# A change to a kernel

A Trainium2 kernel in raw Bass. Each change is traced through the code before it is run; then its result is given, and at the end why.

## The inputs

From the reference program:

~~~python
kernel_name = 'mk_decoder_preln_d1_seqx_r4_e7ee21'
~~~

The reference program's inputs, by name, type and shape:

~~~text
x: float32 [4, 1024, 256]
ctx_1024: float32 [4, 77, 256]
mask_BxSxS2_ik0: int32 [4, 1024, 77]
L0_attn_qkv_w: float32 [768, 256]
L0_attn_qkv_b: float32 [768]
L0_attn_out_w: float32 [256, 256]
L0_attn_out_b: float32 [256]
L0_xattn_Wq: float32 [256, 256]
L0_xattn_bq: float32 [256]
L0_xattn_Wk: float32 [256, 256]
L0_xattn_bk: float32 [256]
L0_xattn_Wv: float32 [256, 256]
L0_xattn_bv: float32 [256]
L0_xattn_Wo: float32 [256, 256]
L0_xattn_bo: float32 [256]
L0_ffn_index_b: int32 [512]
L0_ffn_index_t: int32 [512]
L0_ffn_sw1: float32 [128, 256]
L0_ffn_sb1: float32 [128]
L0_ffn_sw2: float32 [128, 256]
L0_ffn_sb2: float32 [128]
L0_ffn_sw3: float32 [256, 128]
L0_ffn_sb3: float32 [256]
L0_ffn_s_ln_g: float32 [128]
L0_ffn_s_ln_b: float32 [128]
L0_ffn_sg_w: float32 [1, 256]
L0_ffn_sg_b: float32 [1]
L0_ffn_eg_w: float32 [8, 256]
L0_ffn_eg_b: float32 [8]
L0_ffn_exp_bias: float32 [8]
L0_ffn_ew1: float32 [8, 128, 256]
L0_ffn_eb1: float32 [8, 128]
L0_ffn_ew2: float32 [8, 128, 256]
L0_ffn_eb2: float32 [8, 128]
L0_ffn_ew3: float32 [8, 256, 128]
L0_ffn_eb3: float32 [8, 256]
L0_ffn_sel_ln_g: float32 [128]
L0_ffn_sel_ln_b: float32 [128]
~~~

## The kernel

This version passes the check below. Parts that the changes do not touch are left out, as marked.

~~~python
from collections import namedtuple
from contextlib import ExitStack
import concourse.bass as bass
from concourse import mybir
F32 = mybir.dt.float32
BF16 = mybir.dt.bfloat16
I32 = mybir.dt.int32
U32 = mybir.dt.uint32
ALU = mybir.AluOpType
ACT = mybir.ActivationFunctionType
P = 128
NB, S, D = 4, 1024, 256
TPB = S // P
NT = NB * TPB
# ... lines 15 to 28 left out
GT = 4
NG = NT // GT
GW = GT * P
AHEAD = 8
# ... lines 33 to 36 left out
UNITS = (tuple(("F", g) for g in range(6)) + (("G", 0),) + tuple(("F", g) for g in range(6, NG - 1))
         + (("F", NG - 1),) + tuple(("M", k) for k in range(NMG)))
NU = len(UNITS)
AT = {u: n for n, u in enumerate(UNITS)}
GATHERED = AT[("G", 0)]
FIRST_M = AT[("M", 0)]
# ... lines 43 to 46 left out
def wait(eng, sem, value):
    if value > 0:
        eng.wait_ge(sem, value)
def decoder_block(nc, A):
    ctx = ExitStack()
    with ctx:
        def sb(name, shape, dt=F32):
            return ctx.enter_context(nc.sbuf_tensor(name, shape, dt))
        def sem(name):
            return ctx.enter_context(nc.semaphore(name))
        ident = sb("ident", [P, P])
# ... lines 58 to 64 left out
        mean128 = sb("mean128", [P, P])
# ... lines 66 to 80 left out
        w_3 = sb("w_3", [P, D])
        b_3 = sb("b_3", [P, D])
        ln_g = sb("ln_g", [P, 2])
        ln_b = sb("ln_b", [P, 2])
        lnb_wide = sb("lnb_wide", [P, P])
        w_3c = sb("w_3c", [P, D])
        y_bias = sb("y_bias", [P, D])
# ... lines 88 to 106 left out
        mv_first = sb("mv_first", [P, AHEAD + 1, 2])
        first_stats = sb("first_stats", [P, AHEAD + 1, 6])
        ve_first = sb("ve_first", [P, AHEAD + 1])
        nm_first = sb("nm_first", [P, AHEAD + 1])
        r_first = sb("r_first", [P, AHEAD + 1])
        nr_first = sb("nr_first", [P, AHEAD + 1])
        neg_many = sb("neg_many", [P, AHEAD + 1])
# ... lines 114 to 155 left out
        w_xk, w_xq, w_xv, w_xo = (prep_[:, n * CH * D:(n + 1) * CH * D].rearrange("p (c n) -> p c n", c=CH)
# ... lines 157 to 217 left out
        pair_max = sb("pair_max", [P, MT])
        pair_d = sb("pair_d", [P, MT, 2])
        pair_e = sb("pair_e", [P, MT, 2])
        pair_sum = sb("pair_sum", [P, MT])
        pair_r = sb("pair_r", [P, MT])
        mix = sb("mix", [P, MT, 2])
        g_zstats = sb("g_zstats", [P, MT, 6])
# ... lines 225 to 233 stand in the diff
        rden_in = [sem(f"rden_in{j}") for j in range(GT)]
        mask_in = [sem(f"mask_in{g}") for g in range(2)]
        rows_stored = [sem(f"rows_stored{g}") for g in range(NG)]
        out_stored = sem("out_stored")
        (t1_done, qk_done, v_done, s_done, ktr_done, st_done, t2_done, sc_done, num_done, den_done, ptr_done,
         out_done, px_done, prep_pe, t3_done, x1_done, x12_done, ztr_done, y_done) = (
            sem(f"pe_{n}") for n in ("t1", "qk", "v", "s", "ktr", "st", "t2", "xscore", "num", "den", "ptr",
                                     "out", "px", "prep", "t3", "x1", "x12", "ztr", "y"))
        (s_copied, h1_ready, h1t_ready, ktok_ready, qpar_ready, h2t_ready, exp_done, pt_ready, prep_act,
          h3_ready, h3t_ready, hx_ready, th_ready) = (
            sem(f"act_{n}") for n in ("s", "h1", "h1t", "ktok", "qpar", "h2t", "exp", "pt", "prep",
                                      "h3", "h3t", "hx", "th"))
        (x1_ready, x2_ready, stat_done, mv_ready, s_masked, qk_ready, qkc_ready, ksum_ready, state_ready,
         v_ready, max_done, nmx_ready, attn_ready, den_ready, rden_ready, rsum_done, xmask_ready, prep_dve,
         init_dve, first_stat, mv_first_ready, u_ready, z_ready, zstat_done, zmv_ready, out_ready) = (
            sem(f"dve_{n}") for n in ("x1", "x2", "stat", "mv", "s_masked", "qk", "qkc", "ksum", "state",
                                      "v", "max", "nmx", "attn", "den", "rden", "rsum", "xmask", "prep",
                                      "init", "first_stat", "mv_first", "u", "z", "zstat", "zmv", "out"))
        (init_pool, s_pooled, ve_ready, rr_ready, nr_ready, h2_ready, x_biased, xbias_ready,
         first_chain, zve_ready, zr_ready, x2_biased, wide_ready) = (
            sem(f"pool_{n}") for n in ("init", "s", "ve", "rr", "nr", "h2", "x_biased", "xbias",
                                       "first", "zve", "zr", "x2_biased", "wide"))
        logit_pe, rank_pe, mxa_done, mztr_done = (
            sem(f"pe_g_{n}") for n in ("logit", "rank", "mxa", "mztr"))
        elog_done, mth_ready, mzt_ready, pair_exp, hg_scaled = (
            sem(f"act_g_{n}") for n in ("elog", "mth", "mzt", "pair", "hg"))
        (idx_ready, cols_ready, g_stat, g_agg, logit_ready, gate_chain, onehot_ready, pair_ready,
         rank_read, slot_ready, block_ready, mu_ready, mz_ready, mstat_done, mzmv_ready, mzn_ready, ys_ready, gsh_ready,
         ga_ready, meta_ready, token_ready) = (
            sem(f"dve_g_{n}") for n in ("idx", "cols", "stat", "agg", "logit", "gate", "onehot", "pair",
                                        "rank_read", "slot", "block", "mu", "mz", "mstat", "mzmv", "mzn", "ys", "gsh",
                                        "ga", "meta", "token"))
        h3_pooled, g_ve, g_nr, hg_ready, mve_ready, mr_ready = (
            sem(f"pool_g_{n}") for n in ("h3", "ve", "nr", "hg", "mve", "mr"))
        zeroed, placed = sem("zeroed"), sem("placed")
        hs_loaded = [sem(f"hs_loaded{k}") for k in range(NMG)]
        gathered = sem("gathered")
        emptied, based = sem("emptied"), sem("based")
        base_loaded = [sem(f"base_loaded{k}") for k in range(NMG)]
        scattered = sem("scattered")
        x_v = A["x"].rearrange("(g j p) d -> g p j d", p=P, j=GT)
        mask_v = A["mask"].rearrange("(g j p) k -> g p j k", p=P, j=NT // 2)
        out_v = A["out"].rearrange("(g j p) d -> g p j d", p=P, j=GT)
        rows = A["rows"].rearrange("n (a d) -> (n a) d", a=2)[0:NT * P, :]
        rows_v = rows.rearrange("(t p) d -> t p d", p=P)
        rows_2 = A["rows"].rearrange("n (a d) -> (n a) d", a=2)
# ... lines 280 to 282 left out
        to_base = A["rows"].rearrange("n d -> (n d)")[0:n_base * BW].rearrange("(n d) -> n d", d=BW)
# ... lines 284 to 293 left out
        def kind(n):
            return UNITS[n][0] if 0 <= n < NU else ""
# ... lines 296 to 311 left out
        def parts(n):
            return ((0, 2), (2, size(n))) if n == NU - 1 else ((0, size(n)),)
# ... lines 314 to 320 left out
        def _(sp):
            def load(dst, src, done):
                sp.dma_start(dst, src).then_inc(done, 16)
            def wide(name, n=P):
                return A[name].partition_broadcast(n)
            def chunks(name):
                return A[name].rearrange("(c p) n -> p c n", p=P)
# ... lines 328 to 335 stand in the diff
            load(b_qk[:, :], A["b_qk"], b_qkv_in)
            load(b_v[:, :], wide("b_v"), b_qkv_in)
            load(x[:, GT:2 * GT, :], x_v[1], x_in[1])
            load(w_xo, chunks("w_xo"), w_xo_in)
            load(b_xo[:, :], wide("b_xo", KX), w_xo_in)
            load(x[:, 2 * GT:3 * GT, :], x_v[2], x_in[2])
            load(w_12[:, :, :], chunks("w_12"), w_ffn_in)
            for c in range(2):
                load(b_12[:, c:c + 1], A["b_12"].rearrange("(c p o) -> c p o", p=P, o=1)[c], w_ffn_in)
            load(w_3[:, :], A["w_3"], w_ffn_in)
            load(b_3[:, :], wide("b_3"), w_ffn_in)
            load(ln_g[:, :], A["ln_g"], w_ffn_in)
            load(ln_b[:, :], A["ln_b"], w_ffn_in)
            for g in range(3, NG):
                load(x[:, g * GT:(g + 1) * GT, :], x_v[g], x_in[g])
# ... lines 351 to 359 left out
            sp.wait_ge(x1_ready, 1)
            load(we_12[:, :, :, :], A["we_12"].rearrange("e (c p) n -> p e c n", p=P), w_moe_in)
            load(we_3[:, :, :], A["we_3"].rearrange("e p n -> p e n"), w_moe_in)
            sp.wait_ge(init_pool, 1)
            for part in range(3):
                rows_of = slice(32 * part, 32 * part + NE)
                load(be[rows_of, 0:2 * HF], A["be_12"], w_moe_in)
                load(be[rows_of, 2 * HF:2 * HF + D], A["be_3"], w_moe_in)
            load(w_gate[:, :, :], chunks("w_gate"), w_moe_in)
            load(b_gate[:, :], wide("b_gate"), w_moe_in)
            load(b_pick[:, :], wide("b_pick"), w_moe_in)
            load(idx_b[:, :], A["idx_b"], w_moe_in)
            load(idx_t[:, :], A["idx_t"], w_moe_in)
            load(hs_v, empty[:, 0:D].unsqueeze(1).to_broadcast([P, NBLK, D]), zeroed)
            for t in range(NT):
                if t % GT == 1 and t // GT + 1 < NG:
                    spread(t // GT + 1)
                if t == 2 * TPB:
                    load(base_v, empty[:, :].unsqueeze(1).to_broadcast([P, NBLK, BW]), emptied)
                sp.wait_ge(x2_ready, t + 1)
                sp.dma_start(rows_v[t], x[:, t, :]).then_inc(rows_stored[t // GT], 16)
            def store_out(g):
                for lo, hi in ((0, GT),) if g < NG - 1 else ((0, 2), (2, GT)):
# ... lines 383 to 388 left out
            for n, (what, k) in enumerate(UNITS):
# ... lines 390 to 394 left out
                if n == FIRST_M - 1:
# ... lines 396 to 400 left out
            sp.wait_ge(out_stored, 16 * (NG + 1))
            sp.wait_ge(scattered, 16 * NBLK)
        @block.tensor
        def _(pe):
            def transpose(dst, src):
                return pe.transpose(dst, src, ident[:, :])
# ... lines 407 to 424 left out
            def scores(t):
                slot = (t // GT) % 2
                wait(pe, qk_ready, 4 * (t // GT) + 2)
# ... lines 428 to 430 left out
                for ch in range(CH):
                    for r in range(RG):
                        rows = slice(32 * r, 32 * r + 32)
                        both = sbank[r][:, 2 * ch * P:2 * (ch + 1) * P].rearrange("p (s n) -> p s n", s=2)
# ... lines 435 to 437 left out
            def denominators(g):
# ... lines 439 to 442 left out
                for ch in range(CH):
                    for j in range(GT):
                        mm = pe.matmul(bank[2][32 * j:32 * j + 32, D:D + P], to_heads[:, ch, :],
                                       qkc(g % 2, ch)[:, tok(j)], start=(ch == 0), stop=(ch == CH - 1),
                                       skip_group_check=True)
                mm.then_inc(den_done, 1)
            def from_state(t):
                slot = (t // GT) % 2
                wait(pe, h1t_ready, min(t + 1 + AHEAD + 1, NT))
                wait(pe, x2_ready, t - 2)
                wait(pe, wide_ready, updates(t))
                for ch in range(CH):
                    pe.matmul(bank[3][:, ch * P:(ch + 1) * P],
                              state_wide[:, (t - 1) % 2, ch, :, :].rearrange("p r e -> p (r e)"),
                              qall(slot, ch)[:, tok(t)], start=(ch == 0), stop=False, skip_group_check=True)
            def numerators(t):
                wait(pe, h1t_ready, min(t + 1 + AHEAD + 1, NT))
# ... lines 460 to 464 left out
                for ch in range(CH):
                    for par in range(2):
                        for r in range(RG):
                            head = HC * ch + 2 * r + par
                            v_of = vp[:, t % 3, head // 2, 32 * par:32 * par + 32]
                            mm = pe.matmul(bank[3][32 * r:32 * r + 32, ch * P:(ch + 1) * P], v_of,
                                           s_t[:, r, 2 * ch + par, :], start=(first and ch + par == 0),
                                           stop=(ch + par == 2), skip_group_check=True)
                mm.then_inc(num_done, 1)
            def step(pe, i):
                K, M, B, F, V = i, i - 1, i - 3, i + AHEAD, i + 1
# ... lines 476 to 482 left out
                if is_tile(K):
                    wait(pe, qk_ready, 4 * (K // GT) + 2)
# ... lines 485 to 490 left out
                if g < NG:
                    wait(pe, x1_ready, i - 1)
# ... lines 493 to 505 left out
                                       start=(ch == 0), stop=(ch == CH - 1))
                    mm.then_inc(sc_done, 1)
                if is_tile(V):
                    wait(pe, ktok_ready, K + 1)
                    values(V)
                if i > NT:
# ... lines 512 to 517 stand in the diff
                    wait(pe, ktok_ready, K + 1)
                    wait(pe, x2_ready, i - 3)
                    wait(pe, h1t_ready, min(i + AHEAD + 1, NT))
                    wait(pe, v_ready, K + 1)
                    for ch in range(CH):
                        for r in range(RG):
                            col = D + ch * 2 * HD
                            v_of = vp[:, K % 3, RG * ch + r, :].rearrange("p (q e) -> p q e", q=4)[:, 0:4:3, :]
                            mm = pe.matmul(bank[3][32 * r:32 * r + 32, col:col + 2 * HD],
                                           k_tok[:, K % 2, ch * P + 32 * r:ch * P + 32 * r + 32], v_of,
                                           start=True, stop=True, skip_group_check=True)
                    mm.then_inc(st_done, 1)
                if is_tile(K) and K % GT == 0:
# ... lines 531 to 537 stand in the diff
                    wait(pe, exp_done, B + 1)
                    transpose(bank[1][0:KX, 0:P], prob[:, B % 2, :]).then_inc(ptr_done, 1)
                if i >= NT:
                    to_features(pe, i - NT)
# ... lines 542 to 547 stand in the diff
                    mm.then_inc(out_done, 1)
                if is_tile(B):
                    wait(pe, pt_ready, B + 1)
                    if is_tile(M):
                        wait(pe, attn_ready, M + 1)
                    if is_tile(K):
                        wait(pe, state_ready, 2 * updates(K + 1))
                    pe.matmul(bank[3][:, 0:D], prob_t[:, B % 2, :], w_value[0:KX, B // TPB, :], start=True, stop=True)\
                        .then_inc(px_done, 1)
                if i >= NT:
                    z_features(pe, i - NT - 2)
                    y_products(pe, i - NT - 2)
            def context(pe, n, fo):
                mm = None
                w = (w_xk, w_xv)[n]
                for ec in range(CH):
                    mm = pe.matmul(sbank[2 * n + fo][:, 0:NB * KX], w[:, ec, fo * P:(fo + 1) * P],
# ... lines 565 to 570 stand in the diff
                                   xk_t[:, fc, :], start=(fc == 0), stop=(fc == CH - 1))
                mm.then_inc(prep_pe, 1)
            def score_bias(pe):
                pe.wait_ge(qk_ready, 4)
                pe.wait_ge(prep_dve, 1)
                for fc in range(CH):
                    mm = pe.matmul(sbank[2][:, 0:NB * KX], bq_wide[:, fc, :], xk_t[:, fc, :],
                                   start=(fc == 0), stop=(fc == CH - 1))
                mm.then_inc(prep_pe, 1)
            def value_tables(pe, pr):
                pe.wait_ge(w_xo_in, 16 * 2)
                pe.wait_ge(prep_act, 6)
                for i in range(2):
                    bt = 2 * pr + i
                    for fc in range(CH):
                        mm = pe.matmul(sbank[3 - 3 * pr][0:KX, i * D:(i + 1) * D], xv_t[:, fc, bt * KX:(bt + 1) * KX],
                                       w_xo[:, fc, :], start=(fc == 0), stop=(fc == CH - 1))
# ... lines 588 to 595 stand in the diff
                    return
                k = UNITS[n][1]
                wait(pe, h3t_ready, 2 * n)
                if kind(n) == "F":
                    wait(pe, s_masked, on_dve(NT))
                    wait(pe, s_copied, on_act(NT))
                    wait(pe, h3_ready, 2 * (k + 1))
# ... lines 603 to 608 left out
                for ch in range(CH):
                    for j in range(size(n)):
# ... lines 611 to 616 left out
                        mm = transpose(sbank[ch][:, j * P:(j + 1) * P], src)
                mm.then_inc(t3_done, 1)
            def gate_products(pe, n, half, expert=None, load_expert=None):
                if not 0 <= n < NU:
                    return
                if half == 0:
# ... lines 623 to 626 left out
                if is_dense(n):
                    for ch in range(CH):
                        mm = pe.matmul(sbank[2 + half][:, :], w_12[:, ch, half * HF:(half + 1) * HF], h3t[:, n % 2, ch, :],
                                       start=(ch == 0), stop=(ch == CH - 1))
                        if ch == CH - 1:
                            mm.then_inc((x1_done, x12_done)[half], 1)
                        if load_expert and half:
                            load_expert()
                else:
                    k = UNITS[n][1]
                    for j in range(2 * half, min(2 * half + 2, size(n))):
                        b = GT * k + j
                        dst = sbank[2 + half][:, (j % 2) * D:(j % 2 + 1) * D]
# ... lines 640 to 646 left out
                    mm.then_inc((mxa_done, x12_done)[half], 1)
                    if half == 1:
                        load_expert()
            def z_features(pe, n):
                if is_dense(n):
                    wait(pe, x1_ready, NT)
                    wait(pe, z_ready, dense(n) + 1)
                    wait(pe, zmv_ready, GT * dense(n))
                    wait(pe, mzt_ready, ahead(n, "M"))
                    for j in range(GT):
                        mm = transpose(bank[0][:, j * P:(j + 1) * P], z_t[:, n % 2, j * P:(j + 1) * P])
                    mm.then_inc(ztr_done, 1)
                if is_moe(n):
                    k = UNITS[n][1]
                    wait(pe, zmv_ready, GT * dense(n))
                    wait(pe, mzt_ready, k)
                    for lo, hi in parts(n):
                        for j in range(lo, hi):
                            wait(pe, mzn_ready, GT * k + j + 1)
                            mm = transpose(bank[part_bank(n, lo)][:, j * P:(j + 1) * P], m_z[:, j, :])
                        mm.then_inc(mztr_done, 1)
            def y_products(pe, n, expert=None, load_expert=None):
                if not 0 <= n < NU:
                    return
                if is_dense(n):
                    wait(pe, x1_ready, NT)
                    wait(pe, den_ready, NG)
# ... lines 674 to 678 left out
                for j in range(size(n)):
                    if is_moe(n) and j % 2 == 0:
                        wait(pe, ys_ready, GT * UNITS[n][1] - 2 + j)
                    if is_dense(n):
                        w = w_3c[:, :]
# ... lines 684 to 695 left out
            def route_logits(pe):
                n = GATHERED
                pe.wait_ge(w_moe_in, 16 * 13)
# ... lines 699 to 705 left out
            def route_ranks(pe):
# ... lines 707 to 710 left out
                pe.matmul(bank[3][:, 0:MT * NE], causal16[:, :], flat16, start=True, stop=False, skip_group_check=True)
                for m in range(MT - 1):
                    later = onehot16[:, m:m + 1, :].to_broadcast([P, MT - 1 - m, NE])
                    pe.matmul(bank[3][:, (m + 1) * NE:MT * NE], ones16[:, :], later, start=False, stop=False,
                              skip_group_check=True)
                for m in range(MT):
                    mm = pe.matmul(bank[3][:, MT * NE:(MT + 1) * NE], ones16[:, :], onehot16[:, m, :], start=False,
                                   stop=(m == MT - 1), skip_group_check=True)
                mm.then_inc(rank_pe, 1)
            pe.wait_ge(ones_set, 1)
            for n in range(14):
                pe.matmul(sbank[3][:, :], ones16[:, :], ones16[:, 0:1].to_broadcast([P, 512]), start=True, stop=True)
# ... lines 723 to 732 stand in the diff
                if t % 2:
                    score_table(pe, t // 2)
            pe.wait_ge(w_qk_in, 16 * 2)
            for blk in range(4):
                wait(pe, prep_act, (5, 6, 6, 6)[blk])
                qk_block(0, blk, sbank[blk])
            pe.wait_ge(b_qkv_in, 16 * 3)
            values(0)
            for t in range(GT, AHEAD - 2):
                wait(pe, h1t_ready, t - 1)
                tr_h1(t, bank[2 + t % 2])
            score_bias(pe)
            for t in range(AHEAD - 2, AHEAD):
# ... lines 746 to 752 stand in the diff
            for i in range(NT + 4):
                step(pe, i)
            expert = []
            def load_expert():
                b = len(expert)
# ... lines 758 to 768 stand in the diff
                if q == GATHERED:
                    route_ranks(pe)
                y_products(pe, q - 1, expert, load_expert if q == FIRST_M - 1 else None)
                if q == FIRST_M - 1:
                    to_features(pe, q + 1)
                if q == GATHERED - 1:
                    route_logits(pe)
        @block.scalar
        def _(act):
# ... lines 778 to 789 left out
            def parities(g, ch):
                for par in range(2):
                    wait(act, qk_ready, 4 * g + 3 + ch)
# ... lines 793 to 795 left out
            def step(act, i):
                K, M, B, F = i, i - 1, i - 3, i + AHEAD
                g, blk = i // GT + 1, i % GT
                if is_tile(M):
                    for r in range(on_act(M + 1) - on_act(M)):
                        wait(act, s_done, M + 1)
                        wait(act, num_done, M)
                        copy(flat(s_t[:, r, :, :]), sbank[r][:, :]).then_inc(s_copied, 1)
# ... lines 804 to 809 left out
                if is_tile(F):
                    if i == 0:
                        act.wait_ge(first_chain, 16)
                        norm_h1(F, nr_first[:, AHEAD:AHEAD + 1], r_first[:, AHEAD:AHEAD + 1])
# ... lines 814 to 824 left out
                if g < NG and blk >= 2:
# ... lines 826 to 839 left out
            def evict_context(n, fo):
                dst, i = ((xk_t, 1), (xv_t, 2))[n]
                act.wait_ge(prep_pe, 2 * n + fo + 1)
                act.activation(dst[:, fo, :], sbank[2 * n + fo][:, 0:NB * KX], ACT.Identity,
                               bias=b_xqkv[:, i, fo:fo + 1]).then_inc(prep_act, 1)
            def evict_table(eo):
                act.wait_ge(prep_pe, 5 + eo)
                copy(w_score[:, eo, :], sbank[eo][:, 0:NB * KX]).then_inc(prep_act, 1)
# ... lines 848 to 866 left out
            def evict_features(n):
                if 0 <= n < NU:
                    for ch in range(CH):
                        wait(act, t3_done, n + 1)
                        wait(act, x12_done, n - 1)
                        copy(h3t[:, n % 2, ch, 0:P * size(n)], sbank[ch][:, 0:P * size(n)]).then_inc(h3t_ready, 1)
            def gates(n, half):
                if is_dense(n):
                    if half == 0:
# ... lines 876 to 878 left out
                        act.activation(hx, sbank[2][:, :], ACT.Identity, bias=hb_1[:, 0:1], scale=0.5)\
# ... lines 880 to 882 left out
                elif is_moe(n):
                    k = UNITS[n][1]
                    own = slice(2 * half, min(2 * half + 2, size(n)))
                    if half == 0:
# ... lines 887 to 889 left out
                    wait(act, mu_ready, 2 * k + half - 1)
                    x1 = sbank[2 + half][:, :].rearrange("p (b s n) -> p b s n", b=2, s=2)[:, 0:own.stop - own.start, 0, :]
                    act.activation(m_th[:, own, :], x1, ACT.Tanh, scale=0.5).then_inc(mth_ready, 1)
            def evict_z(n):
                if is_moe(n):
                    wait(act, y_done, rows_ahead(n - 1))
                    for p, (lo, hi) in enumerate(parts(n)):
# ... lines 897 to 903 stand in the diff
            act.dma_start(parity[:, :], A["parity"]).then_inc(consts_in, 16)
            act.dma_start(own_wide[:, :], A["own_head"]).then_inc(consts_in, 16)
            act.dma_start(iota8[:, :], A["iota8"]).then_inc(consts_in, 16)
            act.dma_start(w_out[:, :, :], A["w_out"].rearrange("(c p) n -> p c n", p=P)).then_inc(consts_in, 16)
            act.dma_start(b_out[:, :], A["b_out"].partition_broadcast(P)).then_inc(consts_in, 16)
            act.wait_ge(w_xk_in, 16 * 3)
            for fo in range(CH):
# ... lines 911 to 918 left out
            for t in range(GT, AHEAD):
# ... lines 920 to 923 left out
                if t == AHEAD - 1:
                    act.wait_ge(prep_pe, 7)
                    copy(c_score[:, :], sbank[2][:, 0:NB * KX]).then_inc(prep_act, 1)
            evict_h1(AHEAD - 1, bank[2 + (AHEAD - 1) % 2])
            act.wait_ge(consts_in, 16 * 6)
            for ch in range(CH):
                parities(0, ch)
            for i in range(NT + 4):
# ... lines 932 to 944 stand in the diff
                    act.wait_ge(logit_ready, 1)
                    act.activation(e_log[:, :, :], logit[:, :, :], ACT.Exp, scale=-1.0).then_inc(elog_done, 1)
        @block.vector
        def _(dve):
            def heads(t):
                return t.rearrange("p (a s e) -> p a s e", s=2, e=HD)
            def qk_evict(n, src):
# ... lines 952 to 957 left out
                dve.tensor_scalar(dst, src[:, :], b_qk[:, cb:cb + 1], EPS, ALU.add, ALU.max).then_inc(qk_ready, 1)
# ... lines 959 to 963 left out
            def sum_keys(g, ch):
                wait(dve, qk_ready, 4 * g + ch + 1)
# ... lines 966 to 970 left out
            def by_queries(g, ch):
                wait(dve, qk_ready, 4 * g + 3 + ch)
# ... lines 973 to 990 left out
            def mask_scores(t, lo=0, hi=RG):
                own = range(on_act(t + 1) - on_act(t), RG)
                for r in own[lo:hi]:
                    wait(dve, s_done, t + 1)
                    wait(dve, num_done, t)
                    dve.tensor_tensor(s_t[:, r, :, :], sbank[r][:, :].rearrange("p (s q) -> p s q", s=4),
                                      causal[:, :].unsqueeze(1).to_broadcast([P, 4, P]), ALU.mult)\
                        .then_inc(s_masked, 1)
            def step(dve, i):
                K, M, X1, B, X2, V, L = i, i - 1, i - 2, i - 3, i - 4, i + 1, i + AHEAD + 1
# ... lines 1001 to 1003 left out
                if is_tile(X1):
                    wait(dve, out_done, X1 + 1)
                    wait(dve, x_biased, X1 + 1)
                    dve.tensor_tensor(x[:, X1, :], bank[0][:, 0:D], x[:, X1, :], ALU.add).then_inc(x1_ready, 1)
# ... lines 1008 to 1020 left out
                for k, t in norms:
                    if k == 0:
                        wait(dve, x_in[t // GT], 16)
                    elif k == 1:
                        wait(dve, x1_ready, t + 1)
# ... lines 1026 to 1036 left out
                if g < NG:
# ... lines 1038 to 1042 left out
                if i % GT == 0 and i // GT < NG:
# ... lines 1044 to 1050 left out
                    dve.wait_ge(init_pool, 1)
                    dve.wait_ge(sc_done, B + 1)
                    wait(dve, exp_done, B - 1)
                    dve.wait_ge(xbias_ready, B // GT + 1)
                    dve.tensor_tensor_reduce(sc[:, B % 2, :], bank[1][:, 0:KX], xbias[:, (B // GT) % 2, B % GT, :], 1.0, -LOW,
                                             ALU.add, ALU.max, mx[:, B % 2:B % 2 + 1]).then_inc(max_done, 1)
                if is_tile(B):
# ... lines 1058 to 1063 stand in the diff
                    if i % GT == 3:
                        by_queries(g, 0)
                if is_tile(M):
                    wait(dve, num_done, M + 1)
                    dve.wait_ge(rden_in[M % GT], 16 * CH * (M // GT + 1))
                    if is_tile(K):
                        wait(dve, st_done, updates(K + 1))
# ... lines 1071 to 1078 left out
                if g < NG and i % GT == 3:
# ... lines 1080 to 1085 left out
                if i >= NT:
                    if i == NT + 1:
                        expert_constants()
                    y_evict(i - NT - 3)
                    gated(i - NT - 1)
            def prep(dve):
                dve.wait_ge(w_ffn_in, 16 * 7)
                dve.tensor_copy(lnb_wide[:, :], ln_b[:, 0:1].to_broadcast([P, P])).then_inc(prep_dve, 1)
                dve.tensor_scalar(hb_1[:, :], b_12[:, 0:1], 0.5, None, ALU.mult)
                dve.tensor_scalar(w_3c[:, :], w_3[:, :], ln_g[:, 0:1], None, ALU.mult).then_inc(prep_dve, 1)
                dve.wait_ge(w_xo_in, 16 * 2)
                for pr in range(2):
                    dve.wait_ge(prep_pe, 8 + pr)
                    for i in range(2):
# ... lines 1100 to 1108 stand in the diff
                if is_moe(n) and lo == 0:
                    k = UNITS[n][1]
                    b = blocks_of(k)
                    dve.wait_ge(base_loaded[k], 16)
                    dve.tensor_copy(token_u[:, b.start:b.stop], res[:, b.start:b.stop, D + 1]).then_inc(token_ready, 1)
                for j in range(lo, min(hi, size(n))):
                    y = bank[1 + j // 2][:, (j % 2) * D:(j % 2 + 1) * D]
                    wait(dve, y_done, rows_ahead(n) + min(j + 2 - j % 2, size(n)))
                    if is_dense(n):
                        wait(dve, zr_ready, dense(n) + 1)
                        rstd = z_r[:, dense(n) % 2, j:j + 1]
                    if kind(n) == "F":
                        t = GT * UNITS[n][1] + j
                        wait(dve, x2_biased, UNITS[n][1] + 1)
                        dve.scalar_tensor_tensor(out=x[:, t, :], in0=y, scalar=rstd, in1=x[:, t, :],
                                                 op0=ALU.mult, op1=ALU.add).then_inc(out_ready, 1)
                    elif kind(n) == "G":
                        dve.scalar_tensor_tensor(out=g_sh[:, j, :], in0=y, scalar=rstd, in1=y_bias[:, :],
                                                 op0=ALU.mult, op1=ALU.add).then_inc(gsh_ready, 1)
                    else:
                        b = GT * UNITS[n][1] + j
                        dve.scalar_tensor_tensor(out=res[:, b, 0:D], in0=y, scalar=res[:, b, D:D + 1], in1=res[:, b, 0:D],
                                                 op0=ALU.mult, op1=ALU.add).then_inc(ys_ready, 1)
            def gated(n):
                if is_dense(n):
# ... lines 1134 to 1140 left out
                    dve.scalar_tensor_tensor(out=z_t[:, n % 2, :], in0=sbank[3][:, :], scalar=b_12[:, 1:2], in1=hx,
                                             op0=ALU.add, op1=ALU.mult).then_inc(z_ready, 1)
                elif is_moe(n):
                    k = UNITS[n][1]
                    for half in range(2):
                        own = slice(2 * half, min(2 * half + 2, size(n)))
                        x12 = sbank[2 + half][:, :].rearrange("p (b s n) -> p b s n", b=2, s=2)[:, 0:own.stop - own.start]
                        dve.wait_ge(mth_ready, 2 * k + half + 1)
                        wait(dve, mz_ready, 2 * k + half - 1)
                        dve.scalar_tensor_tensor(out=m_u[:, own, :], in0=m_th[:, own, :], scalar=1.0,
                                                 in1=x12[:, :, 0, :], op0=ALU.add, op1=ALU.mult).then_inc(mu_ready, 1)
                        dve.wait_ge(mu_ready, 2 * k + half + 1)
# ... lines 1153 to 1164 left out
            def normalize_blocks(n):
                if is_moe(n):
                    k = UNITS[n][1]
                    for j, b in enumerate(blocks_of(k)):
                        dve.wait_ge(mr_ready, k + 1)
                        dve.wait_ge(mzmv_ready, b + 1)
                        dve.tensor_scalar(m_z[:, j, :], m_z[:, j, :], g_zmv[:, j, 0:1], m_r[:, k, j:j + 1],
                                          ALU.subtract, ALU.mult).then_inc(mzn_ready, 1)
# ... lines 1173 to 1183 left out
            def expert_constants():
                dve.wait_ge(w_moe_in, 16 * 13)
                dve.scalar_tensor_tensor(out=idx_f[:, :], in0=idx_b[:, :], scalar=float(S), in1=idx_t[:, :],
                                         op0=ALU.mult, op1=ALU.add).then_inc(idx_ready, 1)
                dve.tensor_copy(causal16[:, :], causal[:, :]).then_inc(cols_ready, 1)
                dve.tensor_tensor_scan(iota12[:, :], zero1[:, 0:1].to_broadcast([P, 12]),
                                       one1[:, 0:1].to_broadcast([P, 12]), -1.0, ALU.add, ALU.add).then_inc(cols_ready, 1)
                dve.wait_ge(idx_ready, 1)
                dve.tensor_copy(idx_u[:, :], idx_f[:, :]).then_inc(idx_ready, 1)
                dve.wait_ge(cols_ready, 2)
                dve.tensor_scalar(iota128[:, :], iota12[:, 0:MT], float(P), None, ALU.mult).then_inc(cols_ready, 1)
# ... lines 1195 to 1201 stand in the diff
                    then_wait(dve.tensor_copy(be_mid[:, :], be_rest[:, :]))
                    then_wait(dve.tensor_copy(be_16[32:32 + NE, :], be_rest[32:32 + NE, :]))
                if part == 2:
                    then_wait(dve.tensor_tensor(be_rest[:, :], be_rest[:, :], be_mid[:, :], ALU.subtract))
                    then_wait(dve.tensor_copy(be_16[64:64 + NE, :], be_rest[64:64 + NE, :]))
                if part == 3:
                    rows = slice(0, BIAS_ROWS)
                    then_wait(dve.tensor_tensor(own_expert[:, :], ident[rows, 0:NE], ident[rows, 32:32 + NE], ALU.add))
                    then_wait(dve.tensor_tensor(own_expert[:, :], own_expert[:, :], ident[rows, 64:64 + NE], ALU.add))
# ... lines 1211 to 1243 left out
            def choose_slots():
# ... lines 1245 to 1252 left out
                then_wait(dve.tensor_tensor(base[:, :], end_block[:, :], blocks[:, :], ALU.subtract))
# ... lines 1254 to 1277 left out
            def weigh():
# ... lines 1279 to 1282 left out
                dve.tensor_tensor(pair_d[:, :, :], pair[:, :, :], pair_max[:, :].unsqueeze(2).to_broadcast([P, MT, 2]),
                                  ALU.subtract).then_inc(pair_ready, 1)
# ... lines 1285 to 1305 left out
            dve.wait_ge(w_xk_in, 16 * 3)
            dve.tensor_copy(bq_wide[:, :, :], b_xqkv[:, 0, :].unsqueeze(2).to_broadcast([P, CH, P])).then_inc(prep_dve, 1)
# ... lines 1308 to 1311 left out
            dve.wait_ge(b_qkv_in, 16 * 3)
            dve.tensor_scalar(b_qk[:, :], b_qk[:, :], EPS, None, ALU.add).then_inc(init_dve, 1)
            first_stats_of(GT, AHEAD)
            dve.wait_ge(init_dve, 1)
            dve.wait_ge(init_pool, 1)
            for n in range(4):
                qk_evict(n, sbank[n])
            v_evict(0)
            for ch in range(CH):
                sum_keys(0, ch)
            for ch in range(CH):
# ... lines 1323 to 1329 stand in the diff
            own = own_wide[:, :].rearrange("p (h v) -> p h v", h=HC)[:, :, HD]
            for ch in range(CH):
                dve.tensor_copy(to_heads[:, ch, HC * ch:HC * (ch + 1)], own).then_inc(init_dve, 1)
            pairs = own_wide[:, :].rearrange("p (r s v) -> p r s v", r=RG, s=2)[:, :, :, HD]
            dve.tensor_tensor(own_pair[:, :], pairs[:, :, 0], pairs[:, :, 1], ALU.add).then_inc(init_dve, 1)
            prep(dve)
            for i in range(NT + 4):
                step(dve, i)
            z_variance(1)
            for q in range(3, NU + 2):
                if 3 <= q < 7:
                    split_biases(q - 3)
                if q == GATHERED - 2:
# ... lines 1343 to 1355 stand in the diff
                gated(q)
                if q != FIRST_M:
                    z_variance(q - 1)
                if q == GATHERED:
                    choose_slots()
                if q == GATHERED + 1:
                    map_blocks()
# ... lines 1363 to 1368 left out
        def _(pool):
            first_chain_at = {0: 0, 2: 4, GT: 8, AHEAD: 12}
            def chain_first(lo, hi):
                n = hi - lo
                k = first_chain_at[lo]
                pool.wait_ge(mv_first_ready, hi)
                pool.tensor_scalar(ve_first[:, lo:hi], mv_first[:, lo:hi, 1], LN_EPS, 1.0, ALU.add, ALU.mult)\
                    .then_inc(first_chain, 1)
                pool.tensor_scalar(nm_first[:, lo:hi], mv_first[:, lo:hi, 0], -1.0, 1.0, ALU.mult, ALU.mult)\
                    .then_inc(first_chain, 1)
                pool.wait_ge(first_chain, k + 2)
                pool.tensor_tensor(r_first[:, lo:hi], ve_first[:, lo:hi], neg_many[:, 0:n], ALU.pow)\
                    .then_inc(first_chain, 1)
                pool.wait_ge(first_chain, k + 3)
                pool.tensor_tensor(nr_first[:, lo:hi], nm_first[:, lo:hi], r_first[:, lo:hi], ALU.mult)\
                    .then_inc(first_chain, 1)
            def step(pool, i):
                K, M, X1, X2, L = i, i - 1, i - 2, i - 4, i + AHEAD + 1
# ... lines 1387 to 1410 left out
                if is_tile(X1):
                    wait(pool, t2_done, X1 - 1)
                    wait(pool, x1_ready, X1 + 1)
# ... lines 1414 to 1418 left out
                if i % GT == 0 and i // GT < NG:
# ... lines 1420 to 1437 left out
                        wait(pool, t3_done, AT[("F", G - 1)] + 1)
                    wait(pool, x2_ready, t + 1)
                    pool.tensor_scalar(h3[:, j, :], x[:, t, :], nm[:, s, 2:3], rr[:, s, 2:3], ALU.add, ALU.mult)\
                        .then_inc(h3_pooled, 1)
            def bias_tiles(n):
                if kind(n) == "F":
                    G = UNITS[n][1]
# ... lines 1445 to 1450 stand in the diff
            def invert_variance(n):
                if is_dense(n):
                    d = dense(n)
                    wait(pool, zmv_ready, GT * (d + 1))
                    pool.tensor_scalar(z_ve[:, :], z_mv[:, :, 1], LN_EPS, 1.0, ALU.add, ALU.mult).then_inc(zve_ready, 1)
                    pool.wait_ge(zve_ready, d + 1)
# ... lines 1457 to 1489 left out
            pool.memset(ones16[:, :], 1.0).then_inc(ones_set, 1)
            pool.memset(neg_half[:, :], -0.5)
            pool.memset(neg_many[:, :], -0.5)
            pool.memset(mean128[:, :], 1.0 / HF)
            pool.memset(zero1[:, :], 0.0)
            pool.memset(one1[:, :], 1.0)
            pool.memset(empty[:, 0:BW - 1], 0.0)
            pool.memset(empty[:, BW - 1:BW], float(NOWHERE))
            pool.memset(vp[:, :, :, :], 0.0)
            pool.memset(mv[:, :, :, :], 1.0)
            pool.memset(be[:, :], 0.0).then_inc(init_pool, 1)
            pool.wait_ge(init_pool, 1)
# ... lines 1502 to 1511 stand in the diff
                if i == NT - 2:
                    norm_h3(0)
                if NT <= i < NT + 3:
                    at(i - NT - 1)
            norm_h3(4)
            pool.wait_ge(idx_ready, 2)
            pool.wait_ge(rows_stored[NG - 1], 16 * GT)
# ... lines 1519 to 1529 left out
            def scatter_blocks(n):
                if is_moe(n):
                    k = UNITS[n][1]
                    pool.wait_ge(token_ready, k + 1)
                    pool.wait_ge(out_stored, 16 * (NG + 1))
                    for b in blocks_of(k):
                        pool.wait_ge(ys_ready, b + 1)
                        pool.indirect_dma_start(out=A["out"], out_offset=bass.IndirectOffsetOnAxis(token_u[:, b:b + 1], 0),
                                                in_=res[:, b, 0:D], in_offset=None, bounds_check=NB * S - 1,
                                                oob_is_err=False).then_inc(scattered, 16)
            for q in range(3, NU + 2):
# ... lines 1541 to 1568 left out
def kernel(**inputs):
# ... lines 1570 to 1576 left out
    arrays = {
# ... lines 1578 to 1585 left out
        "w_xq": a["L0_xattn_Wq"],
        "w_xk": t(a["L0_xattn_Wk"]),
        "w_xv": t(a["L0_xattn_Wv"]),
        "w_xo": t(a["L0_xattn_Wo"]),
# ... lines 1590 to 1593 left out
        "w_3": t(a["L0_ffn_sw3"]),
        "b_3": a["L0_ffn_sb3"],
# ... lines 1596 to 1606 left out
        "ident": np.eye(P, dtype=np.float32),
# ... lines 1608 to 1614 left out
    A = {k: nc.dram_tensor(f"in_{k}", v.shape, mybir.dt.from_np(v.dtype), kind="ExternalInput").ap()
         for k, v in arrays.items()}
    A["rows"] = nc.dram_tensor("rows", (NB * S, 2 * D), F32, kind="Internal").ap()
    A["out"] = nc.dram_tensor("out_0", (NB * S, D), F32, kind="ExternalOutput").ap()
    decoder_block(nc, A)
    r = run_bass_kernel_spmd(nc, [{f"in_{k}": v for k, v in arrays.items()}], core_ids=[0])
    return r.results[0]["out_0"].reshape(NB, S, D)
~~~

## The check

Each version is built for the chip and then run in the instruction-level simulator with its race detector on. The run must end, and the outputs must be finite and agree with the reference within bounds. A version can fail by a data race, a semaphore race, a deadlock, NaN or inf, wrong values, a read of memory that it has not written, or a refusal by the build. The simulator fills memory that was never written with NaN and refuses most reads of bytes that still belong to an earlier tile.

## Change 1, to the kernel above

~~~diff
--- before.py
+++ after.py
@@ -225,9 +225,9 @@
         g_zmv = sb("g_zmv", [P, MT, 2])
         sbank = [ctx.enter_context(nc.psum_tensor(f"sbank{i}", [P, 512], F32)) for i in range(RG)]
         bank = [ctx.enter_context(nc.psum_tensor(f"bank{i}", [P, 512], F32)) for i in range(4)]
-        ident_in, consts_in, ones_set = sem("ident_in"), sem("consts_in"), sem("ones_set")
-        b_qkv_in, w_xk_in, w_xvq_in, w_xo_in, w_ffn_in, w_moe_in = (
-            sem(f"{n}_in") for n in ("b_qkv", "w_xk", "w_xvq", "w_xo", "w_ffn", "w_moe"))
+        ident_xv_in, consts_in, ones_set = sem("ident_xv_in"), sem("consts_in"), sem("ones_set")
+        b_qkv_in, w_xk_in, w_xq_in, w_xo_in, w_ffn_in, w_moe_in = (
+            sem(f"{n}_in") for n in ("b_qkv", "w_xk", "w_xq", "w_xo", "w_ffn", "w_moe"))
         w_qk_in = sem("w_qk_in")
         x_first = [sem(f"x_first{h}") for h in range(2)]
         x_in = [None] + [sem(f"x_in{g}") for g in range(1, NG)]
@@ -328,8 +328,8 @@
             load(w_xk, chunks("w_xk"), w_xk_in)
             for h in range(2):
                 load(x[:, 2 * h:2 * h + 2, :], x_v[0][:, 2 * h:2 * h + 2, :], x_first[h])
-            load(w_xv, chunks("w_xv"), w_xvq_in)
-            load(w_xq, chunks("w_xq"), w_xvq_in)
+            load(w_xv, chunks("w_xv"), ident_xv_in)
+            load(w_xq, chunks("w_xq"), w_xq_in)
             for n in (1, 0, 2):
                 part = slice(n * D, (n + 1) * D)
                 load(w_qkv[:, :, part], chunks("w_qkv")[:, :, part], w_qk_in if n < 2 else b_qkv_in)
@@ -512,6 +512,10 @@
                     gate_products(pe, i - NT - 1, 1)
                 if is_tile(M) and not starts(M):
                     from_state(M)
+                if i == NT - 1:
+                    wait(pe, x1_ready, i - 1)
+                    wait(pe, qk_ready, 4 * NG)
+                    centre_w3(pe)
                 if is_tile(M):
                     numerators(M)
                 if is_tile(K) and (K + 1) % TPB:
@@ -531,7 +535,7 @@
                     denominators(K // GT)
                 if i == 0:
                     pe.wait_ge(prep_act, 7)
-                    pe.wait_ge(prep_dve, 6)
+                    pe.wait_ge(prep_dve, 5)
                 if is_tile(K):
                     scores(K)
                 if is_tile(B):
@@ -542,6 +546,8 @@
                 if is_tile(M):
                     wait(pe, attn_ready, M + 1)
                     wait(pe, qk_ready, min(4 * NG, 4 * g + i % GT + 1))
+                    if i == NT - 1:
+                        pe.wait_ge(prep_dve, 6)
                     for ch in range(CH):
                         mm = pe.matmul(bank[0][:, 0:D], attn_t[:, M % 2, ch, :], w_out[:, ch, :],
                                        start=(ch == 0), stop=(ch == CH - 1))
@@ -565,6 +571,7 @@
                                    ctx_t[:, ec, :], start=(ec == 0), stop=(ec == CH - 1))
                 mm.then_inc(prep_pe, 1)
             def score_table(pe, eo):
+                pe.wait_ge(w_xq_in, 16)
                 pe.wait_ge(prep_act, 2)
                 for fc in range(CH):
                     mm = pe.matmul(sbank[eo][:, 0:NB * KX], w_xq[:, fc, eo * P:(eo + 1) * P],
@@ -588,8 +595,8 @@
                 mm.then_inc(prep_pe, 1)
             def centre_w3(pe):
                 pe.wait_ge(prep_dve, 3)
-                pe.matmul(sbank[1][:, 0:D], lnb_wide[:, :], w_3[:, :], start=True, stop=False, skip_group_check=True)
-                pe.matmul(sbank[1][:, D:2 * D], mean128[:, :], w_3c[:, :], start=False, stop=True,
+                pe.matmul(bank[0][:, 0:D], lnb_wide[:, :], w_3[:, :], start=True, stop=False, skip_group_check=True)
+                pe.matmul(bank[0][:, D:2 * D], mean128[:, :], w_3c[:, :], start=False, stop=True,
                           skip_group_check=True).then_inc(prep_pe, 1)
             def to_features(pe, n):
                 if not 0 <= n < NU:
@@ -723,10 +730,9 @@
             pe.wait_ge(w_xk_in, 16 * 3)
             for fo in range(CH):
                 context(pe, 0, fo)
-            pe.wait_ge(w_xvq_in, 16 * 2)
+            pe.wait_ge(ident_xv_in, 16 * 2)
             for fo in range(CH):
                 context(pe, 1, fo)
-            pe.wait_ge(ident_in, 16)
             for t in range(GT):
                 wait(pe, h1t_ready, t - 1)
                 tr_h1(t, bank[2 + t % 2])
@@ -746,7 +752,6 @@
                 wait(pe, h1t_ready, t - 1)
                 tr_h1(t, bank[2 + t % 2])
                 value_tables(pe, t % 2)
-            centre_w3(pe)
             pe.wait_ge(init_dve, 5)
             pe.wait_ge(consts_in, 16 * 6)
             pe.wait_ge(h1t_ready, AHEAD)
@@ -758,11 +763,13 @@
                 if b < NBLK:
                     expert.append(pe.value_load(block_i[0:1, b:b + 1], min_val=0, max_val=NE - 1))
             for q in range(3, NU + 1):
+                if q == FIRST_M:
+                    z_features(pe, q - 1)
                 for half in range(2):
                     if q == FIRST_M - 1 and half:
                         pe.wait_ge(block_ready, 1)
                     gate_products(pe, q, half, expert, load_expert if FIRST_M - 1 <= q < NU else None)
-                    if half == (0 if FIRST_M <= q < NU else 1):
+                    if q != FIRST_M and half == (0 if FIRST_M < q < NU else 1):
                         z_features(pe, q - 1)
                 if q != FIRST_M - 1:
                     to_features(pe, q + 1)
@@ -897,7 +904,7 @@
                         wait(act, mztr_done, UNITS[n][1] + 1 + p)
                         act.activation(z_t[:, n % 2, P * lo:P * hi], bank[part_bank(n, lo)][:, P * lo:P * hi], ACT.Identity,
                                        bias=ln_b[:, 1:2], scale=ln_g[:, 1:2]).then_inc(mzt_ready, 1)
-            act.dma_start(ident[:, :], A["ident"]).then_inc(ident_in, 16)
+            act.dma_start(ident[:, :], A["ident"]).then_inc(ident_xv_in, 16)
             act.dma_start(ctx_t, A["ctx_t"].rearrange("(c p) n -> p c n", p=P)).then_inc(w_xk_in, 16)
             act.dma_start(b_xqkv[:, :, :], A["b_xqkv"]).then_inc(w_xk_in, 16)
             act.dma_start(causal[:, :], A["causal"]).then_inc(consts_in, 16)
@@ -932,13 +939,16 @@
                 step(act, i)
             for q in range(3, NU + 1):
                 gates(q, 0)
+                if q > FIRST_M:
+                    evict_z(q - 1)
                 gates(q, 1)
                 if q == GATHERED + 2:
                     act.wait_ge(pair_ready, 1)
                     act.activation(pair_e[:, :, :], pair_d[:, :, :], ACT.Exp).then_inc(pair_exp, 1)
                 if q == GATHERED - 1:
                     scale_gathered()
-                evict_z(q - 1)
+                if q <= FIRST_M:
+                    evict_z(q - 1)
                 evict_features(q + 1)
                 norm_h3(q + 2)
                 if q == GATHERED - 1:
@@ -1058,6 +1068,8 @@
                     wait(dve, max_done, B + 1)
                     dve.tensor_scalar(nmx[:, B % 2:B % 2 + 1], mx[:, B % 2:B % 2 + 1], -XSCALE, None, ALU.mult)\
                         .then_inc(nmx_ready, 1)
+                if i == NT - 1:
+                    centre_w3()
                 if g < NG:
                     if i % GT in (1, 2):
                         sum_keys(g, i % GT - 1)
@@ -1100,9 +1112,10 @@
                         last = dve.tensor_tensor(w_value[:, 2 * pr + i, :], sbank[3 - 3 * pr][0:KX, i * D:(i + 1) * D],
                                                  b_xo[:, :], ALU.add)
                     last.then_inc(prep_dve, 1)
+            def centre_w3():
                 dve.wait_ge(prep_pe, 10)
-                dve.tensor_tensor(y_bias[:, :], sbank[1][:, 0:D], b_3[:, :], ALU.add)
-                dve.tensor_tensor(w_3c[:, :], w_3c[:, :], sbank[1][:, D:2 * D], ALU.subtract).then_inc(prep_dve, 1)
+                dve.tensor_tensor(y_bias[:, :], bank[0][:, 0:D], b_3[:, :], ALU.add)
+                dve.tensor_tensor(w_3c[:, :], w_3c[:, :], bank[0][:, D:2 * D], ALU.subtract).then_inc(prep_dve, 1)
             def y_evict(n, lo=0, hi=GT):
                 if not 0 <= n < NU:
                     return
@@ -1195,7 +1208,7 @@
             def split_biases(part):
                 if part == 0:
                     dve.wait_ge(w_moe_in, 16 * 13)
-                    dve.wait_ge(ident_in, 16)
+                    dve.wait_ge(ident_xv_in, 16 * 2)
                     then_wait(dve.tensor_copy(be_16[:, :], be[:, :]))
                     then_wait(dve.tensor_tensor(be_rest[:, :], be[:, :], be_16[:, :], ALU.subtract))
                 if part == 1:
@@ -1323,7 +1336,7 @@
                 by_queries(0, ch)
             first_stats_of(AHEAD, AHEAD + 1)
             dve.wait_ge(consts_in, 16 * 6)
-            dve.wait_ge(ident_in, 16)
+            dve.wait_ge(ident_xv_in, 16 * 2)
             dve.tensor_copy(ident16[:, :], ident[:, :]).then_inc(init_dve, 1)
             dve.memset(to_heads[:, :, :], 0.0).then_inc(init_dve, 1)
             dve.wait_ge(init_dve, 3)
@@ -1343,13 +1356,13 @@
                     gathered_stats()
                 if q == FIRST_M + 1:
                     normalize_blocks(q - 1)
-                y_evict(q - 2, 0, GT if q != NU else 2)
+                y_evict(q - 2, 0, 2 if FIRST_M + 2 <= q <= NU else GT)
                 if q == GATHERED:
                     add_gate_bias()
                     choose_experts()
                 if q != FIRST_M + 1:
                     normalize_blocks(q - 1)
-                if q == NU:
+                if FIRST_M + 2 <= q <= NU:
                     y_evict(q - 2, 2)
                 if q == FIRST_M:
                     z_variance(q - 1)
@@ -1445,6 +1458,7 @@
                     wait(pool, h3_ready, 2 * (G + 1))
                     wait(pool, h3_pooled, 2 * (G + 1))
                     wait(pool, rows_stored[G], 16 * GT)
+                    wait(pool, prep_dve, 6)
                     tiles = x[:, GT * G:GT * (G + 1), :]
                     pool.tensor_tensor(tiles, tiles, y_bias[:, :].unsqueeze(1).to_broadcast([P, GT, D]), ALU.add)\
                         .then_inc(x2_biased, 1)
@@ -1502,10 +1516,10 @@
             chain_first(0, 2)
             chain_first(2, GT)
             chain_first(GT, AHEAD)
-            chain_first(AHEAD, AHEAD + 1)
             for h in range(2):
                 n = NT // 2
                 pool.dma_start(xmask[:, h * n:(h + 1) * n, :], mask_v[h]).then_inc(mask_in[h], 16)
+            chain_first(AHEAD, AHEAD + 1)
             pool.wait_ge(consts_in, 16 * 6)
             for i in range(NT + 4):
                 step(pool, i)
~~~

### Trace

1. The hunks in diff order.
- `ident_in` becomes `ident_xv_in`, and `w_xvq_in` splits: `w_xv` increments `ident_xv_in`, `w_xq` increments `w_xq_in`.
- PE step: at `i == NT - 1`, `centre_w3(pe)` runs before `numerators(M)`. The wait at i = 0 drops from `prep_dve` 6 to 5. A wait for 6 now precedes the out product of step 31.
- `score_table` waits for `w_xq_in` 16.
- PE and DVE `centre_w3` move from `sbank[1]` to `bank[0]`.
- PE prologue: the wait becomes `ident_xv_in` 32, and the prologue `centre_w3` is gone.
- PE tail: at q = FIRST_M, `z_features(8)` comes before both gate halves.
- ACT: the ident DMA uses the new name. For q > FIRST_M, `evict_z(q-1)` sits between the gates.
- DVE: `centre_w3()` runs in step 31. Its ident waits become 32. `y_evict(q-2)` is split for FIRST_M+2 <= q <= NU.
- Pool: `bias_tiles` waits for `prep_dve` 6, and the mask DMAs go before `chain_first(AHEAD, AHEAD+1)`.

2. Can `ident_xv_in` be met by one DMA's partial counts? The ident DMA (ACT queue) and `w_xv` (SP queue) give 16 each, 32 in total. Every printed wait asks for 32, which needs all increments of both. The Trainium skill's DMA page warns that an intermediate value says nothing about which bytes landed; no printed wait uses one. The removed PE wait for ident stood before `tr_h1`; the wait for 32 before `context(pe, 1, fo)` precedes it on the same queue.

3. `w_xq` is read in `score_table`, which now begins with `pe.wait_ge(w_xq_in, 16)`. One DMA feeds that semaphore. SP issues it without waiting on PE, so the wait is met.

4. Counts of `prep_pe`: context 4, tables 5 and 6, score_bias 7, value tables 8 and 9, centre 10. The order of increments is unchanged. `prep_dve`: `bq_wide` 1, `lnb_wide` 2, `w_3c` 3, value tables 4 and 5, centre 6. At i = 0 PE waits for 5, which covers both `w_value` evictions from `sbank[3]` and `sbank[0]`. `sbank[1]` was last read by `qk_evict(1)`, before `prep` on DVE and behind `qk_ready` 4 in `score_bias`. The lower number leaves nothing in the score banks unread.

5. Is `bank[0]` free when PE writes it in step 31? NT = 32, NG = 8. The out product of tile 29 (PE step 30) is read by DVE in step 31 with X1 = 29, giving `x1_ready` 30. PE waits for `x1_ready`, i - 1 = 30. The Q/K evictions total 4*8 = 32, and `wait(pe, qk_ready, 4 * NG)` covers them. No Q/K block is issued at i = 31, since g = 8. The destinations of the h2 transposes and `values` are left out; the printed out product and its guards treat `bank[0]` as guarded by exactly these two semaphores.

6. Does PE overwrite `bank[0]` before DVE reads it? After `centre_w3(pe)` in step 31 come `numerators(30)` in `bank[3]`, no state product because (31+1) % 8 = 0, no denominators because 31 % 4 = 3, scores in the score banks, and a transpose in `bank[1]`. Then the out product waits for `prep_dve` 6, which DVE's last read of `bank[0]` increments. No second engine is in the bank meanwhile.

7. Is there a cycle between PE and DVE in step 31? DVE, before `centre_w3()`, needs `out_done` 30 (PE step 30), `sc_done` 29 (printed in PE step 31 ahead of the centre block), and `num_done` 30 for masking (PE step 30). PE, before its centre products, needs `x1_ready` 30, produced early in DVE step 31, plus `x2_ready` 28 in `from_state(30)`. X2 = 27 gives count 28 and rests on `px_done` 28 from PE step 30. Where DVE issues x2 in the step is left out. If it came after `centre_w3()`, `from_state` would block. However, `from_state` waits for `x2_ready, t - 2` = 28 and the state product uses i - 3 = 28 as well; at step 30 they would want 27. DVE step 31 after the centre begins with key sums (g < NG only), then attention of M = 30 with `wait(dve, num_done, M + 1)` = 31. If x2(27) followed that, `from_state(30)`, which comes before `numerators(30)`, would already deadlock in the passing code. So x2(27) lies before the wait for `num_done` 31. Between `centre_w3()` and that wait only `sum_keys` and `by_queries` are printed, and both are under `g < NG`. Hence x2(27) is ahead of the centre, and there is no cycle.

8. The arithmetic of the centre. `start=True` on columns 0:256 clears the bits of the whole 2 KiB bank. The second product has `start=False` on 256:512, finds clear bits and overwrites, as the PSUM rules state. Each DVE instruction has a single PSUM input, the other being `b_3` or `w_3c`. The in-place write of `w_3c` follows `prep_pe` 10, so PE has finished reading it. `mean128` is ordered through `init_pool` and then `init_dve` 5.

9. Readers of the late results: the dense `y_products` reads `w_3c` only from i = NT + 2, behind PE's own wait for 6. `bias_tiles` reads `y_bias` behind the new `wait(pool, prep_dve, 6)`. The G eviction reads `y_bias` on DVE long after `out_done` of later tiles. Could Pool's wait block DVE step 31? The printed Pool calls of that stage are `at(i - NT - 1)` for i >= NT, after the Pool steps that DVE step 31 uses. The body of `at` is left out.

10. Pool prologue: the mask DMAs write `xmask` and signal `mask_in`, each with its own semaphore. `first_chain` still runs 12 to 16, and ACT waits for 16. Nothing in the DMAs waits on the chain.

11. Tail at q = 9 (FIRST_M; the units before it are 8 F and 1 G). `z_features(8)` needs `z_ready` 9 from DVE `gated(8)` in q = 8 and `zmv_ready` 32 from `z_variance(7)` in q = 8. Neither needs PE of q = 9. DVE q = 9 does `z_variance(8)` before `gated(9)`, so the earlier transpose suits it. The loop condition `q != FIRST_M` prevents a second call. For q = NU the half-1 branch remains.

12. ACT at q = 10: `gates(10,0)`, then `evict_z(9)`, which waits for `mztr_done` 1. PE issues that transpose after half 0, needing `mzn_ready` 1..4. DVE q = 10 runs `normalize_blocks(9)` before `gated(10)`, so it does not need `gates(10,1)` first. At q = 11, `normalize_blocks(10)` also precedes `gated(11)`, and `gates(11,0)` needs `mu_ready` 3 from `gated(10)`. `z_t[:, n%2]` is guarded by `y_done, rows_ahead(n - 1)`. The cycle question is settled for every M unit by the same order.

13. The split at q = 11: `y_evict(9,0,2)`, `normalize_blocks(10)`, `y_evict(9,2)`. Rows 2 and 3 are evicted once, and `token_ready` increments only with `lo == 0`. `ys_ready` stays in order 1..4. PE `y_products(10)` waits for `ys_ready` 2 for the first bank and 4 for the second, and DVE's second eviction needs only `y_done` of unit 9 from PE q = 10.

14. Could Pool scatter unit 9 before giving `mr_ready` 2? `scatter_blocks(9)` waits for `ys_ready` 4, which now follows `normalize_blocks(10)` and its wait for `mr_ready` 2. Pool's loop body is left out, so this is the unproven place. The original at q = NU already had the same dependence (`y_evict(NU-2, 2)` after `normalize_blocks(NU-1)`), so a uniform Pool order would be sound; an exception there cannot be seen.

15. Weighing: no fault follows from the printed lines. The riskiest new access is the centre product in `bank[0]`, closed by `x1_ready` 30, `qk_ready` 32 and `pe.wait_ge(prep_dve, 6)`. The residual risk is a deadlock through Pool's unseen order. The forecast is that the version will pass.

Verdict before the run: it passes the check (chance of passing: 86 in 100).

### Result

The version passed the check. It also gave the right result on a Trainium2 chip.

## Why change 1 passed

A near version deadlocked:

~~~text
DeadlockException: Deadlock detected!
simulate(): machine quiescent with 15 timeline(s) still parked — deadlock:
  Core 0: PE waits for DVE, DVE waits for PE.
  Core 0: PE is stuck at I-412 (EventSemaphore, just before kernel.py:435): dve_prep (Sem183) is 5 and must be >= 6. DVE I-6674 (TensorTensor, kernel.py:1118) would add 1, but comes 1012 instructions after I-5077, where DVE is stuck.
  Core 0: DVE is stuck at I-50
~~~

From that version to this one:

~~~diff
--- before.py
+++ after.py
@@ -536,5 +536,5 @@
                 if i == 0:
                     pe.wait_ge(prep_act, 7)
-                    pe.wait_ge(prep_dve, 6)
+                    pe.wait_ge(prep_dve, 5)
                 if is_tile(K):
                     scores(K)
@@ -1357,5 +1357,5 @@
                 if q == FIRST_M + 1:
                     normalize_blocks(q - 1)
-                y_evict(q - 2, 0, GT if q < FIRST_M + 2 else 2)
+                y_evict(q - 2, 0, 2 if FIRST_M + 2 <= q <= NU else GT)
                 if q == GATHERED:
                     add_gate_bias()
~~~

The riskiest point is the sixth `prep_dve` increment. It moved from the prologue into DVE step 31, where `if i == NT - 1: centre_w3()` waits for `prep_pe` 10. PE gives that count only in its own step 31. Any PE wait for 6 before that point closes a loop. The rule comes from the code and the message: a wait may not ask for an increment that itself depends on later work of the waiting queue.

This version asks for only 5 at `i == 0`: `bq_wide` 1, `lnb_wide` 2, `w_3c` 3, value tables 4 and 5. It asks for 6 under `i == NT - 1`, after PE's own `centre_w3(pe)` and before the out product reuses `bank[0]`.

The near version kept `pe.wait_ge(prep_dve, 6)` at `i == 0`. Its message shows PE at I-412 with `dve_prep` 5 and 6 needed, and I-6674, the `TensorTensor` that would add 1, 1012 instructions after I-5077, where DVE is stuck. The text breaks off before naming DVE's wait; it is likely for a PE product of an early step. In the kernel before the change the same wait for 6 was safe, because both `centre_w3` halves ran in the prologue. This version also ran correctly on the chip.

The trace in hindsight. The forecast was right. Step 4 decided it with the count of five before step 0; steps 6 and 7 add the late wait for 6 and the absence of a cycle.

Two slips change nothing. Step 5, "guarded by exactly these two semaphores": the printed waits at the out product are `attn_ready` and `qk_ready`, plus the new `prep_dve`; `x1_ready` is printed under `g < NG` and before `centre_w3(pe)`. Step 7, "the state product uses i - 3 = 28 as well": step 31 issues none, as step 6 says, since 32 % 8 = 0.

Steps 5, 7, 9 and 14 rest partly on left-out lines. The pass settles step 14's Pool doubt for the simulator and the chip run. Step 13 traced q = 11 and not the last trip, q = NU + 1. On that trip the near version's other differing line would stop `y_evict` after rows 0 and 1 of the last unit, with no second call for the rest; its run stopped earlier, so the message does not show this second fault.

To carry over. When the last increment of a counted semaphore moves from a prologue into a late loop trip, recount each wait on it and check that none stands on the partner engine before the work that increment needs.
